# A change to a kernel

A Trainium2 kernel in raw Bass. Each change is traced through the code before it is run; then its result is given, and at the end why.

## The inputs

From the reference program:

~~~python
kernel_name = 'mk_metaformer_d1_conv_nchw256_r4_6d8907'
~~~

The reference program's inputs, by name, type and shape:

~~~text
x: float32 [32, 64, 56, 56]
L0_conv_move1_bias: float32 [64]
L0_conv_w3: float32 [64, 64, 3, 3]
L0_conv_bn1_gamma: float32 [64]
L0_conv_bn1_beta: float32 [64]
L0_conv_bn1_mean: float32 [64]
L0_conv_bn1_var: float32 [64]
L0_conv_prelu1_move: float32 [64]
L0_conv_prelu1_slope: float32 [64]
L0_conv_prelu1_bias: float32 [64]
L0_conv_move2_bias: float32 [64]
L0_conv_w_pw: float32 [64, 64, 1, 1]
L0_conv_bn2_gamma: float32 [64]
L0_conv_bn2_beta: float32 [64]
L0_conv_bn2_mean: float32 [64]
L0_conv_bn2_var: float32 [64]
L0_conv_prelu2_move: float32 [64]
L0_conv_prelu2_slope: float32 [64]
L0_conv_prelu2_bias: float32 [64]
L0_ffn_gate_w: float32 [64, 8]
L0_ffn_gate_b: float32 [8]
L0_ffn_w1: float32 [8, 64, 256]
L0_ffn_b1: float32 [8, 256]
L0_ffn_w2: float32 [8, 256, 64]
L0_ffn_b2: float32 [8, 64]
~~~

## The kernel

This version passes the check below. Parts that the changes do not touch are left out, as marked.

~~~python
import concourse.bass as bass
from concourse import mybir
from contextlib import ExitStack
def metaformer_kernel(nc, x, move1, w3, g1, be1, mu1, va1, pm1, ps1, pb1, move2, w_pw,
                      g2, be2, mu2, va2, pm2, ps2, pb2, gate_w, gate_b, w1, b1, w2, b2, out):
    fp32, bf16 = mybir.dt.float32, mybir.dt.bfloat16
    i32, u32 = mybir.dt.int32, mybir.dt.uint32
    ALU, ACT, AX = mybir.AluOpType, mybir.ActivationFunctionType, mybir.AxisListType
    ds = bass.ds
    IMAGES, C, H, W = x.shape
    E, _, F = w1.shape
    HW = H * W
    PAIRS = IMAGES // 2
    P = 2 * C
    TOKENS = IMAGES * HW
    CAPACITY = -(-5 * TOKENS // (4 * E))
    CHUNK_ROWS = 8
    NCH = H // CHUNK_ROWS
    CW = CHUNK_ROWS * W
    TILES = -(-HW // P)
    LAST = HW - (TILES - 1) * P
    SLOTS = 2 * TILES
    assert 2 * LAST == P
    GROUP = 4
    RGROUP = 3
    NG = -(-TILES // RGROUP)
    ME = 2 * E
    GW = P + 2 * E
    HP, WP = H + 2, W + 2
    TAPS = 9
    XBUF, ZBUF = 4, 3
    GATE, TOKEN, KIND = P, P + 2, P + 3
    ROW = P + 4
    SUPER = 256
    SUB = SUPER // P
    TP = TOKENS // 2
    GROUPS = E * E
    NSUP = (TP + GROUPS * (SUPER - 1)) // SUPER
    BLOCKS0 = (HW + GROUPS * (SUPER - 1)) // SUPER
    BLOCKS1 = -(-HW // SUPER)
    BLOCKS = BLOCKS0 + BLOCKS1 * (PAIRS - 1)
    PACK = 1 << (HW + SUPER).bit_length()
    MID = 128
    assert NSUP - MID <= 256 and PACK * NSUP < 1 << 24
    HC = F // C
    KT = F // P
    WCOLS = F + 2 * KT * C + 2 * KT + 1
    W2_AT, B1_AT, B2_AT = F, F + 2 * KT * C, F + 2 * KT * C + 2 * KT
    RING = 8
    STRIDE = 12
    LOAD_AT, ADD_AT = 87, 90
    GROUPS_AT = (0, 1, 2, 3, 4, 5, 6)
    STORE_AT = (18, 19, 20, 21, 22, 23, 23)
    SIDE = 2 * STRIDE
    ROUNDS = 7
    assert SIDE % RING == 0 and LOAD_AT >= RING + BLOCKS0 - 1
    assert all(LOAD_AT + n * STRIDE - RING >= (HW * (n + 1) + GROUPS * (SUPER - 1)) // SUPER - 1 for n in range(2 * ROUNDS + 1))
    assert LOAD_AT + ROUNDS * SIDE <= NSUP and ADD_AT + ROUNDS * SIDE <= NSUP
    PIECES = (7, 6, 6, 6)
    assert sum(PIECES) == TILES and PIECES[0] * GROUPS + GROUPS <= 512
    FILL_ROW, OPEN_ROW = 32, 64
    KROWS = OPEN_ROW + 1
    piece_at = [sum(PIECES[:q]) for q in range(len(PIECES))]
    NPIECE = len(PIECES)
    EPS_C, EPS_T, EPS_BN = 1e-6, 1e-5, 1e-5
    LIMIT = 10000.0
    last_chunk = [min(((min((g + 1) * RGROUP * P, HW)) - 1) // CW, NCH - 1) for g in range(NG)]
    group_tiles = [list(range(g * RGROUP, min((g + 1) * RGROUP, TILES))) for g in range(NG)]
    assert group_tiles[-1] == [TILES - 1]
    scatters = [len(tiles) for tiles in group_tiles]
    group_slot = [min(c + 2, NCH + 1) for c in last_chunk]
    rows = nc.dram_tensor("pairs_by_group", (BLOCKS * SUPER, ROW), fp32).ap()
    done = nc.dram_tensor("results_by_pair", (TP, P), fp32).ap()
    wtab = nc.dram_tensor("weights_by_group", (GROUPS, P, WCOLS), fp32).ap()
    x2d = nc.dram_tensor("block_output", (PAIRS, P, HW), fp32).ap()
    x_v = x.rearrange("(n i) c h w -> n (i c) (h w)", i=2)
    out_v = out.rearrange("(n i) c h w -> n (i c) (h w)", i=2)
    PJ = 28
    PP = HW // PJ
    NG3 = PJ // GROUP
    done_v = done.rearrange("(n p j) c -> n p (j c)", p=PP, j=PJ)
    ctx = ExitStack()
    with ctx:
        def sb(name, shape, dt=fp32):
            return ctx.enter_context(nc.sbuf_tensor(name, shape, dt))
        def sem(name):
            return ctx.enter_context(nc.semaphore(name))
        taken = {}
        def part_of(t, p, *shape):
            n = 1
            for d in shape:
                n *= d
            at = taken.get(t.name, 0)
            taken[t.name] = at + n
            names = "abc"[:len(shape)]
            dims = {k: d for k, d in zip(names, shape)}
            return t[0:p, at:at + n].rearrange(f"p ({' '.join(names)}) -> p {' '.join(names)}", **dims)
        X = sb("X", [P, XBUF * HW])
        Z = sb("Z", [P, ZBUF * HW])
        S1 = sb("S1", [P, 2, HP, WP], bf16)
        X2 = sb("X2", [P, TILES * P])
        ROWS = sb("ROWS", [P, 2, TILES, ROW])
        SQ = sb("SQ", [P, 2, CW])
# ... lines 104 to 110 left out
        SSQ = sb("SSQ", [P, 2, SLOTS])
        SQR = sb("SQR", [P, 2, RGROUP, P])
        LOGS = sb("LOGS", [P, 2, SLOTS, E])
# ... lines 114 to 117 left out
        rowi, parti, owni = (sb(n, [P, TILES], i32) for n in ("rowi", "parti", "owni"))
        onegroup = sb("onegroup", [P, TILES, GROUPS], bf16)
        rowsel2 = sb("rowsel2", [P, PIECES[0], GROUPS])
        onenew = sb("onenew", [P, TILES, GROUPS], bf16)
        tile_tot2 = sb("tile_tot2", [KROWS, GROUPS], bf16)
        fill, opened, grown, added, upto, jump, every = (
            sb(n, [P, GROUPS]) for n in ("fill", "opened", "grown", "added", "upto", "jump", "every"))
        addi = sb("addi", [P, GROUPS], i32)
        newb = sb("newb", [P, GROUPS], bf16)
        used = sb("used", [P, 1])
        logit = sb("logit", [P, SLOTS, E])
# ... lines 129 to 134 left out
        tile_off = sb("tile_off", [SLOTS, SLOTS, E], bf16)
        idx = sb("idx", [P, 2, TILES], u32)
        base = sb("base", [P, E])
        tokf = sb("tokf", [P, TILES])
        ident = sb("ident", [P, P])
        row_weights = sb("row_weights", [P, GW])
        center, gate = row_weights[:, 0:P], row_weights[:, P:GW]
        pick_var = sb("pick_var", [P, NCH, 2 * NCH])
        pick_bc = sb("pick_bc", [2 * NCH, NCH, P])
        upper = sb("upper", [P, P], bf16)
        ones = sb("ones", [P, P], bf16)
        earlier = sb("earlier", [SLOTS, SLOTS], bf16)
        iota8 = sb("iota8", [P, E])
        earlier2 = sb("earlier2", [KROWS, TILES], bf16)
        at_tile = sb("at_tile", [P, 2 * TILES - 1], bf16)
        gw2 = sb("gw2", [P, E])
        gb = sb("gb", [P, E])
        WB = sb("WB", [P, TAPS + 1, P], bf16)
        W3 = part_of(X2, P, C * TAPS)
        ABSW = part_of(X2, P, C * TAPS)
        SW = part_of(X2, P, TAPS + 1, P)
        WPW = sb("WPW", [P, C])
        ABSP = sb("ABSP", [P, C])
        PARAMS = ("va1", "va2", "g1", "g2", "be1", "be2", "mu1", "mu2",
                  "pm1", "pm2", "pb1", "pb2", "ps1", "ps2", "move1", "move2")
        NPAR = len(PARAMS)
        PROWS = NPAR + E * HC + E
        prow = sb("prow", [PROWS, P])
        par = sb("par", [P, PROWS])
        cst = sb("cst", [P, 32])
        biasrow = sb("biasrow", [KROWS, RGROUP, GW], bf16)
        RT = part_of(X, P, RING, SUB, ROW)
        XT = sb("XT", [P, 2, SUPER])
        HB = part_of(X, P, 2, HC, SUPER)
        WR = part_of(X, P, RING, WCOLS)
        YS = sb("YS", [P, 2, SUPER])
        Y2 = sb("Y2", [P, SUB, P])
        SGN = sb("SGN", [P, SUB, P])
        FINITE = sb("FINITE", [P, SUB, P], i32)
        RES = part_of(X, P, RING, SUB, P)
        PAD = sb("PAD", [P, SUB, ROW])
        BB = sb("BB", [P, E, E, 2 * KT + 1])
        RX = ROWS[:].rearrange("p a k r -> p (a k r)")
        kinds = sb("kinds", [1, NSUP])
        bank = [ctx.enter_context(nc.psum_tensor(f"bank{n}", [P, 512], fp32)) for n in range(8)]
        CEN, VARP, CONV, PW, SPREAD, PRE = bank[0], bank[1], bank[2:4], bank[4], bank[5], bank[7]
        second = [g > 0 and group_slot[g] == group_slot[g - 1] for g in range(NG)]
        ROWP = [PRE if second[g] else bank[6] for g in range(NG)]
        TOT0, SUM0 = SLOTS * E, SLOTS * E + E
        TOT2, SUM2 = SUM0 + E, PIECES[0] * GROUPS
        s_param = sem("param_loaded")
        s_gate = sem("gate_loaded")
        s_w = sem("conv_weights_loaded")
        s_fill = sem("constants_filled")
        s_zero = sem("zeroed")
        s_absw = sem("abs_weights")
        s_sgn = sem("sign_weights")
        s_setp = sem("setup_products")
        s_setstep = sem("setup_step")
        s_setsd = sem("setup_sqrt")
        s_const = sem("channel_constants")
        s_x = [sem("x_even_loaded"), sem("x_odd_loaded")]
        s_cen = sem("centered")
        s_xc = sem("centered_copied")
        s_sq = sem("squared")
        s_vp = sem("variance_partial")
        s_v1 = sem("variance_read")
        s_sd1 = sem("rstd_guess_ready")
        s_nw = sem("newton_step")
        s_r1 = sem("rstd_ready")
        s_bc = sem("rstd_spread")
        s_xn = sem("normalized")
        s_s1 = sem("sign1_ready")
        s_cv = sem("conv_done")
        s_z1 = sem("sum1_ready")
        s_n1 = sem("negative1_ready")
        s_q1 = sem("prelu1_ready")
# ... lines 212 to 256 left out
        s_g = sem("gating_step")
        s_res = sem("result_ready")
        s_back = [sem(f"results_scattered_{k}") for k in range(RING)]
        s_rx = [sem("block_even_loaded"), sem("block_odd_loaded")]
        s_in3 = [sem("tokens_even_loaded"), sem("tokens_odd_loaded")]
# ... lines 262 to 266 left out
        FILLS = 25
        GATE_AT = 3 * P
        VAR_STEP = 3
        ROUTE_AT = (0, 0, 5, 10, 11, 15, 15, 22, 23, 24, 33)
        NROUTE = ROUTE_AT[-1]
        GSTEPS = 4
        def wait(eng, s, count):
            if isinstance(count, int) and count <= 0:
                return
            eng.wait_ge(s, count)
        def wait_apart(eng, s, count):
            wait(eng, s, count)
            if not isinstance(count, int):
                eng.sem_inc(s_past, 1)
        def super_tiles(eng, first, end, one):
            passes = (end - first) // RING
            if passes:
                with eng.Fori(0, passes) as n:
                    for u in range(RING):
                        one(n * RING + (first + u), (first + u) % RING)
            for k in range(first + passes * RING, end):
                one(k, k % RING)
        class Pair:
            def __init__(self, n, odd):
                self.n, self.odd = n, odd
            def x(self, c=0, width=HW):
                return ds((self.n % XBUF) * HW + c, width)
            def z(self, c=0, width=CW):
                return ds((self.n % ZBUF) * HW + c, width)
        def software_pipeline(eng, stage, constants=None):
            def run(i, odd):
                pick = lambda k: Pair(i + k, (odd + k) % 2)
                static = isinstance(i, int)
                ok = lambda k: not static or 0 <= i + k < PAIRS
                stage(*(pick(k) if ok(k) else None for k in (2, 1, 0, -1)))
# ... lines 302 to 311 left out
        def hidden(q):
            return (bank[2][:, 0:SUPER], bank[3][:, 0:SUPER], bank[2][:, SUPER:2 * SUPER], bank[4][:, 0:SUPER])[q]
        def image_bank(odd, g):
            return bank[1] if (odd + g) % 2 == 0 else bank[6]
        def T3(odd):
            w = PJ * P
            return Z[0:PP, odd * w:odd * w + w]
        def centered(c, alone):
            return SPREAD if alone and c % 2 else CEN
        WTAB_DMAS = E * (2 + 2 * KT) + 1
# ... lines 322 to 326 left out
        def _(pool):
            n = [0]
            def step(ins):
                n[0] += 1
                ins.then_inc(s_fill, 1)
            def fence():
                pool.wait_ge(s_fill, n[0])
# ... lines 334 to 365 left out
            step(pool.affine_select(out=earlier2[0:TILES, :], in_=earlier2[0:TILES, :], compare_op=ALU.is_gt, fill=0.0,
                                    base=0, pattern=[[1, TILES]], channel_multiplier=-1))
            step(pool.iota(PAD[:, :, TOKEN].bitcast(i32), pattern=[[0, SUB]], base=TP, channel_multiplier=0))
            assert n[0] == FILLS
            def add_block(p, j):
                wait_apart(pool, s_q2, p.n * NCH + j + 1)
                wait_apart(pool, s_x2s[j], p.n * 16)
                old = next(g for g in range(NG) if last_chunk[g] >= j and (g + 1) * RGROUP * P >= (j + 1) * CW
                           or g == NG - 1)
                wait(pool, s_tr, (p.n - 1) * NG + old + 1)
                pool.tensor_tensor(X2[:, j * CW:(j + 1) * CW], Z[:, p.z(j * CW)], X[:, p.x(j * CW, CW)],
                                   ALU.add).then_inc(s_x2, 1)
            def scatter_tiles(p, first, end):
                for k in range(first, end):
                    m = P if k < TILES - 1 else LAST
                    pool.indirect_dma_start(
                        rows, bass.IndirectOffsetOnAxis(ap=idx[0:m, p.odd, k:k + 1], axis=0),
                        ROWS[0:m, p.odd, k, :], None).then_inc(s_sc[p.odd][k // RGROUP], 16)
            def one_pass(con, rou, sca):
                for c in range(NCH):
                    late, j = (con, c - 1) if c else (rou, NCH - 1)
                    if late:
                        add_block(late, j)
                    if sca:
                        if c == 0:
                            wait_apart(pool, s_rr, sca.n + 1)
                            wait_apart(pool, s_pad, sca.n * (16 * NCH) + 16)
                        scatter_tiles(sca, c * TILES // NCH, (c + 1) * TILES // NCH)
            def run(i, odd):
                pick = lambda k: Pair(i + k, (odd + k) % 2) if not isinstance(i, int) or 0 <= i + k < PAIRS else None
                one_pass(pick(0), pick(-1), pick(-2))
            for i in range(4):
                run(i, i % 2)
            with pool.Fori(0, PAIRS // 2 - 2) as n_i:
                run(n_i * 2 + 4, 0)
                run(n_i * 2 + 5, 1)
            for i in range(PAIRS, PAIRS + 2):
                run(i, i % 2)
            def scatter_super(k, u):
                wait_apart(pool, s_res, k + 1)
                for j in range(SUB):
                    pool.indirect_dma_start(
                        done, bass.IndirectOffsetOnAxis(ap=RT[:, u, j, TOKEN:TOKEN + 1].bitcast(u32), axis=0),
                        RES[:, u, j, :], None, bounds_check=TP - 1, oob_is_err=False,
                    ).then_inc(s_back[u], 16)
            super_tiles(pool, 0, NSUP, scatter_super)
        @block.sync
        def _(sp):
            def load(n, j):
                c = slice(j * CW, (j + 1) * CW)
                sp.dma_start(X[:, Pair(n, n % 2).x(j * CW, CW)], x_v[n, :, c]).then_inc(s_x[n % 2], 16)
            def load_pair(n):
                for j in range(NCH):
                    load(n, j)
            load_pair(0)
            for k, ap in enumerate((va1, va2, g1, g2, be1, be2, mu1, mu2)):
                sp.dma_start(prow[k:k + 1, 0:C], ap.rearrange("(a c) -> a c", a=1)).then_inc(s_param, 16)
            sp.dma_start(prow[NPAR:NPAR + E * HC, 0:C], b1.rearrange("e (q m) -> (e q) m", m=C)).then_inc(s_param, 16)
            sp.dma_start(prow[NPAR + E * HC:PROWS, 0:C], b2).then_inc(s_param, 16)
            for k, ap in enumerate((pm1, pm2, pb1, pb2, ps1, ps2, move1, move2)):
                sp.dma_start(prow[8 + k:9 + k, 0:C], ap.rearrange("(a c) -> a c", a=1)).then_inc(s_param, 16)
            for h in range(2):
                sp.dma_start(gw2[h * C:h * C + C, :], gate_w).then_inc(s_gate, 16)
            sp.dma_start(gb[:, :], gate_b.rearrange("(a e) -> a e", a=1).to_broadcast([P, E])).then_inc(s_gate, 16)
            def load_block(q, odd, j):
                c = slice(odd * HW + j * CW, odd * HW + (j + 1) * CW)
                sp.dma_start(RX[:, c], x2d[ds(q, 1), :, j * CW:(j + 1) * CW].rearrange("a p m -> (a p) m")).then_inc(s_rx[odd], 16)
            load_pair(1)
            for k in (2, 3):
                sp.wait_ge(s_x[k % 2], 16 * NCH)
                load_pair(k)
            def clear_blocks(at, m):
                sp.dma_start(rows[at * SUPER:(at + m) * SUPER, :].rearrange("(b p j) c -> p b (j c)", p=P, j=SUB),
                             PAD[:].rearrange("p j c -> p (j c)").unsqueeze(1).to_broadcast([P, m, SUB * ROW])
                             ).then_inc(s_pad, 16)
            def clear_piece(n, j):
                first, end = (BLOCKS1 * (j + k) // NCH for k in range(2))
                clear_blocks(BLOCKS0 + (n - 1) * BLOCKS1 + first, end - first)
            def store_block(n, j):
                c = slice(j * CW, (j + 1) * CW)
                wait(sp, s_x2, n * NCH + j + 1)
                sp.dma_start(x2d[n, :, c], X2[:, c]).then_inc(s_x2s[j], 16)
            def group_weights(e, j):
                if j == 0:
                    sp.dma_start(wtab[e * E:e * E + E, 0:C, 0:F], w1[e:e + 1].to_broadcast([E, C, F])).then_inc(s_wtab, 16)
                if j == 1:
                    sp.dma_start(wtab[e::E, C:P, 0:F], w1[e:e + 1].to_broadcast([E, C, F])).then_inc(s_wtab, 16)
                if 2 <= j < 2 + 2 * KT:
                    t, h = (j - 2) // 2, j % 2
                    part = w2[e:e + 1, t * P:(t + 1) * P, :].to_broadcast([E, P, C])
                    at = W2_AT + (h * KT + t) * C
                    sp.dma_start(wtab[(slice(e * E, e * E + E), slice(e, GROUPS, E))[h], :, at:at + C], part).then_inc(s_wtab, 16)
            sp.wait_ge(s_fill, FILLS)
            clear_blocks(0, BLOCKS0)
            for n in range(PAIRS):
                for j in range(NCH):
                    store_block(n, j)
                    if n + XBUF < PAIRS:
                        load(n + XBUF, j)
                    if n + 1 < PAIRS:
                        if j == 0:
                            sp.wait_ge(s_pad, 16 + 16 * NCH * n)
                        clear_piece(n + 1, j)
                    if 1 <= n <= E:
                        group_weights(n - 1, j)
                if n == E + 1:
                    sp.wait_ge(s_bb, 1)
                    sp.dma_start(wtab[:, :, B1_AT:WCOLS].rearrange("g p w -> p g w"),
                                 BB[:].rearrange("p a b w -> p (a b) w")).then_inc(s_wtab, 16)
            for k in range(2):
                for g in range(NG):
                    sp.wait_ge(s_sc[k][g], 16 * scatters[g] * (PAIRS // 2))
            first_rows = rows[0:NSUP * SUPER, :].rearrange("(b r) c -> r c b", r=SUPER)
            sp.dma_start(kinds[:, :], first_rows[0, KIND:KIND + 1, :], allow_slow_non_contiguous=True).then_inc(s_kind, 16)
            def load_rows(k, u):
                sp.dma_start(RT[:, u], rows[ds(k * SUPER, SUPER), :].rearrange("(p j) c -> p j c", j=SUB)).then_inc(s_rt[u], 16)
            def load_weights(k, u):
                group = sp.value_load(kinds[0:1, ds(k, 1)].bitcast(i32), min_val=0, max_val=GROUPS - 1)
                sp.dma_start(WR[:, u], wtab[ds(group, 1)].rearrange("a p w -> (a p) w")).then_inc(s_rt[u], 16)
            def super_tile(k, u):
                wait(sp, s_back[u], (k - u) * (16 * SUB // RING))
                load_rows(k, u)
                load_weights(k, u)
            for u in range(RING):
                load_rows(u, u)
            sp.wait_ge(s_wtab, 16 * WTAB_DMAS)
            sp.wait_ge(s_kind, 16)
            for u in range(RING):
                load_weights(u, u)
            for j in range(NCH):
                sp.wait_ge(s_x2s[j], 16 * PAIRS)
                for odd in range(2):
                    load_block(odd, odd, j)
            def load3(q, odd, g):
                if g == 0:
                    wait(sp, s_c3, NG3 * (q - 1))
                w = GROUP * P
                sp.dma_start(T3(odd)[:, g * w:(g + 1) * w],
                             done_v[ds(q, 1), :, g * w:(g + 1) * w].rearrange("a p m -> (a p) m")).then_inc(s_in3[odd], 16)
            def reload(q, odd, j):
                if j == 0:
                    wait(sp, s_out[odd], (q - odd) * (8 * NCH))
                load_block(q, odd, j)
            def store3(q, odd, j):
                if j == 0:
                    wait(sp, s_c3, NG3 * (q + 1))
                c = slice(j * CW, (j + 1) * CW)
                sp.dma_start(out_v[ds(q, 1), :, c].rearrange("a p m -> (a p) m"),
                             RX[:, odd * HW + j * CW:odd * HW + (j + 1) * CW]).then_inc(s_out[odd], 16)
            def two_pairs(i, first=False):
                for r in range(SIDE):
                    k = LOAD_AT + r
                    super_tile(i * SIDE + k, k % RING)
                    for odd in range(2):
                        g = r - odd * STRIDE
                        if 0 <= g < NG3:
                            load3(i * 2 + odd, odd, g)
                            if not first:
                                reload(i * 2 + odd, odd, g)
                        for j in range(NCH):
                            at = STORE_AT[j] + odd * STRIDE
                            if r == at % SIDE and not (first and at >= SIDE):
                                store3(i * 2 + odd - at // SIDE * 2, odd, j)
            super_tiles(sp, RING, LOAD_AT, super_tile)
            two_pairs(0, True)
            with sp.Fori(0, ROUNDS - 1) as i_n:
                two_pairs(i_n + 1)
            q = 2 * ROUNDS
            super_tiles(sp, LOAD_AT + ROUNDS * SIDE, NSUP, super_tile)
            for j in range(NCH):
                load3(q, 0, j)
                reload(q, 0, j)
            for j in range(NCH):
                if STORE_AT[j] + STRIDE >= SIDE:
                    store3(q - 1, 1, j)
            for u in range(RING):
                sp.wait_ge(s_back[u], 16 * SUB * len(range(u, NSUP, RING)))
            for j in range(NCH):
                load3(q + 1, 1, j)
# ... lines 545 to 551 left out
        def _(pe):
            mm = nc.tensor.matmul
            pe.wait_ge(s_fill, FILLS)
            def parameters():
                pe.wait_ge(s_setstep, 1)
                nc.tensor.transpose(PRE[0:P, 0:PROWS], prow[:, :], ident[0:PROWS, 0:PROWS]).then_inc(s_setp, 1)
            def sign_weights():
                pe.wait_ge(s_gate, 48)
                mm(PW[:, GATE_AT:GATE_AT + E], center[:, :], gw2[:, :], start=True, stop=True)
                pe.wait_ge(s_sgn, 4)
                for t0 in range(0, TAPS + 1, GROUP):
                    bk = (CONV[0], CONV[1], PW)[t0 // GROUP]
                    for t in range(t0, min(t0 + GROUP, TAPS + 1)):
                        last = nc.tensor.transpose(bk[:, (t - t0) * P:(t - t0 + 1) * P], SW[:, t, :], ident[:, :])
                    last.then_inc(s_setp, 1)
            def bias_row():
                pe.wait_ge(s_gw, 1)
                mm(PRE[0:KROWS, 0:GW], col(CB).to_broadcast([P, KROWS]), row_weights[:, :],
                   start=True, stop=True).then_inc(s_setp, 1)
            def center_chunk(cen, c, alone):
                wait(pe, s_sq, cen.n * NCH + c - alone)
                mm(centered(c, alone)[:, 0:CW], center[:, :], X[:, cen.x(c * CW, CW)],
                   start=True, stop=True).then_inc(s_cen, 1)
                if alone and c == 3:
                    parameters()
                if alone and c == 4:
                    sign_weights()
                if alone and c == NCH - 1:
                    bias_row()
            def group_piece(p, q):
# ... lines 582 to 584 left out
                if q == 0:
                    mm(PRE[:, SUM2:SUM2 + GROUPS], ones[0:TILES, :], tile_tot2[0:TILES, :], start=True, stop=True)
                mm(PRE[:, 0:n * GROUPS], upper[:, :], onegroup[:, k0:k0 + n, :].rearrange("p k g -> p (k g)"),
                   start=True, stop=False)
                for k in range(n):
                    last = mm(PRE[:, k * GROUPS:(k + 1) * GROUPS],
                              earlier2[:, k0 + k:k0 + k + 1].to_broadcast([KROWS, P]), tile_tot2[:, :],
                              start=False, stop=k == n - 1)
                last.then_inc(s_pq, 1)
            def one_pass(cen, nor, con, rou):
                alone = not (nor or con)
                for c in range(NCH):
# ... lines 597 to 602 left out
                    if con:
                        wait(pe, s_s1, con.n * NCH + min(c + 2, NCH))
                        wait(pe, s_z1, con.n * NCH + c - 1)
                        for t in range(TAPS):
                            dy, dx = t // 3, t % 3
                            last = mm(CONV[(con.odd + c) % 2][:, 0:CW], WB[:, t, :],
                                      S1[:, con.odd, c * CHUNK_ROWS + dy:(c + 1) * CHUNK_ROWS + dy, dx:dx + W],
                                      start=t == 0, stop=t == TAPS - 1)
                        last.then_inc(s_cv, 1)
                    if rou and c == 4:
                        pe.wait_ge(s_oh, rou.n + 1)
                        for e in range(E):
                            last = mm(PRE[0:SLOTS, TOT0 + e:TOT0 + e + 1], onehot[:, :, e], ones[:, 0:1],
                                      start=True, stop=True)
                        last.then_inc(s_tt, 1)
                    if rou and c == 5:
                        pe.wait_ge(s_og, rou.n + 1)
                        pe.wait_ge(s_pb, rou.n + 1)
                        for k in range(TILES):
                            last = mm(PRE[0:TILES, TOT2:TOT2 + GROUPS], at_tile[:, TILES - 1 - k:2 * TILES - 1 - k],
                                      onegroup[:, k, :], start=k == 0, stop=k == TILES - 1)
                        last.then_inc(s_t2, 1)
                    if norm:
                        if c == 1:
# ... lines 627 to 633 left out
                    if for_rows:
                        for g in range(NG):
# ... lines 636 to 648 left out
                            for k in group_tiles[g]:
                                at = k % RGROUP * GW
                                last = mm(ROWP[g][:, at:at + GW], X2[:, k * P:(k + 1) * P],
                                          row_weights[:, :], start=False, stop=k == group_tiles[g][-1])
                            last.then_inc(s_tr, 1)
                    if rou and c in (5, 6):
                        group_piece(rou, 0 if c == 5 else 2)
# ... lines 656 to 673 left out
            PT, YT, YB = bank[0], bank[5], bank[7]
            def super_pass(k, ring, t=True, l1=True, l2=True, back=True):
                if t:
                    u = (ring + 1) % RING
                    wait(pe, s_rt[u], (k + 1 - u) * (32 // RING) + 32)
                    wait_apart(pe, s_xt, k + 1)
                    for d in range(SUB):
                        last = nc.tensor.transpose(PT[:, d * P:(d + 1) * P], RT[:, u, d, 0:P], ident[:, :])
                    last.then_inc(s_pt, 1)
                if l1:
                    wait(pe, s_xt, k + 1)
# ... lines 685 to 690 left out
                if l2:
# ... lines 692 to 695 left out
                    for q in range(HC):
                        h = q % 2
                        at = W2_AT + (h * KT + q // 2) * C
                        last = mm(YT[h * C:h * C + C, 0:SUPER], WR[:, b, at:at + C], HB[:, b % 2, q, :],
                                  start=q < 2, stop=q >= HC - 2)
                    last.then_inc(s_y, 1)
                if back:
                    b = ring % 2
                    wait(pe, s_ys, k - 1)
                    wait_apart(pe, s_g, (k - 3) * GSTEPS + 1)
                    for d in range(SUB):
                        last = nc.tensor.transpose(YB[:, d * P:(d + 1) * P], YS[:, b, d * P:(d + 1) * P], ident[:, :])
                    last.then_inc(s_yb, 1)
            super_pass(-1, -1 % RING, l1=False, l2=False, back=False)
            super_pass(0, 0, l2=False, back=False)
            super_pass(1, 1, back=False)
            def image_group(q, odd, g):
                if g == 0:
                    wait(pe, s_in3[odd], (q - odd) * (8 * NG3) + 16 * NG3)
                wait(pe, s_c3, q * NG3 + g - 1)
                for j in range(GROUP):
                    t = (g * GROUP + j) * P
                    last = nc.tensor.transpose(image_bank(odd, g)[:, j * PP:(j + 1) * PP], T3(odd)[:, t:t + P], ident[0:PP, 0:PP])
                last.then_inc(s_t3, 1)
            super_pass(2, 2)
            super_tiles(pe, 3, ADD_AT, super_pass)
            def two_pairs(i):
                for r in range(SIDE):
                    k = ADD_AT + r
                    super_pass(i * SIDE + k, k % RING)
                    if r % STRIDE in GROUPS_AT:
                        image_group(i * 2 + r // STRIDE, r // STRIDE, GROUPS_AT.index(r % STRIDE))
            two_pairs(0)
            with pe.Fori(0, ROUNDS - 1) as i_n:
                two_pairs(i_n + 1)
            for k in range(ADD_AT + ROUNDS * SIDE, NSUP - 1):
                super_pass(k, k % RING)
            super_pass(NSUP - 1, (NSUP - 1) % RING, t=False)
            super_pass(NSUP, NSUP % RING, t=False, l1=False)
            super_pass(NSUP + 1, (NSUP + 1) % RING, t=False, l1=False, l2=False)
            for q in range(2 * ROUNDS, PAIRS):
                for g in range(NG3):
                    image_group(q, q % 2, g)
        @block.scalar
        def _(act):
            A = nc.scalar.activation
# ... lines 742 to 811 left out
            PT, YT = bank[0], bank[5]
            def super_pass(k, ring, t=True, h=True, y=True):
                if t:
                    b = (ring + 1) % 2
                    wait(act, s_pt, k + 2)
                    wait(act, s_h, HC * k)
                    A(XT[:, b, :], PT[:, 0:SUPER], ACT.Copy).then_inc(s_xt, 1)
                if h:
                    wait(act, s_y, k - 1)
                    for q in (1, 0, 2):
                        wait(act, s_h, HC * k + (2 if q == 1 else HC - 1))
                        at = B1_AT + q % 2 * KT + q // 2
                        last = A(HB[:, ring % 2, q, :], hidden(q), ACT.Relu, bias=WR[:, ring, at:at + 1])
                    last.then_inc(s_ha, 1)
                if y:
                    b = (ring - 1) % RING
                    wait(act, s_y, k)
                    wait_apart(act, s_yb, k - 2)
                    A(YS[:, b % 2, :], YT[:, 0:SUPER], ACT.Identity,
                      bias=WR[:, b, B2_AT:B2_AT + 1]).then_inc(s_ys, 1)
            super_pass(-1, -1 % RING, h=False, y=False)
            super_pass(0, 0, y=False)
            super_pass(1, 1)
            super_pass(2, 2)
            super_tiles(act, 3, NSUP - 1, super_pass)
            super_pass(NSUP - 1, (NSUP - 1) % RING, t=False)
            super_pass(NSUP, NSUP % RING, t=False, h=False)
        @block.vector
        def _(dve):
            V = nc.vector
            n = [0]
            def step(ins):
                n[0] += 1
                ins.then_inc(s_setstep, 1)
                dve.wait_ge(s_setstep, n[0])
            V.memset(SW[:], 0.0).then_inc(s_zero, 1)
            V.memset(S1[:].bitcast(u32), 0)
            V.memset(X2[:, HW:TILES * P], 0.0)
            V.memset(base[:], -1.0)
            V.memset(fill[:], float(SUPER))
            V.memset(opened[:], 0.0)
            V.memset(every[:], 1.0)
# ... lines 854 to 859 left out
            step(V.tensor_scalar(col(TA, 2), prm("va1", 2), EPS_BN, None, ALU.add))
            assert n[0] == VAR_STEP
            dve.wait_ge(s_absw, 2)
            step(V.tensor_reduce(col(ABSM), ABSW[:, :], AX.X, ALU.add))
# ... lines 864 to 896 left out
            def part16(t):
                return t[0:KROWS].rearrange("p a b -> p (a b)")[:, 0:GW]
# ... lines 899 to 910 left out
            for h in range(2):
# ... lines 912 to 914 left out
                V.tensor_copy(BB[b, :, :, KT:2 * KT], first.unsqueeze(1).to_broadcast([C, E, E, KT]))
                last = par[b, NPAR + E * HC:PROWS]
                last = last.unsqueeze(2 - h).to_broadcast([C, E, E])
                ins = V.tensor_copy(BB[b, :, :, 2 * KT], last)
            ins.then_inc(s_bb, 1)
            over = lambda ap, m: ap.unsqueeze(1).to_broadcast([P, SLOTS, m])
            spread = lambda ap: ap.unsqueeze(2).to_broadcast([P, SLOTS, E])
            images = lambda ap: ap.rearrange("p (h k) -> p k h", h=2)
            def route(p, c):
                r = [ROUTE_AT[c]]
                def op(ins, s=None):
                    if s is not None:
                        ins.then_inc(s, 1)
                        return
                    r[0] += 1
                    ins.then_inc(s_route, 1)
                    wait(dve, s_route, p.n * NROUTE + r[0])
# ... lines 932 to 967 left out
                if c == 4:
# ... lines 969 to 976 left out
                    V.tensor_scalar(ROWS[:, p.odd, :, KIND].bitcast(i32), chosen[:], float(E * E + E), None, ALU.add)
                    V.tensor_copy(ROWS[:, p.odd, :, TOKEN].bitcast(u32), tokf[:])
                    V.scalar_tensor_tensor(out=ROWS[:, p.odd, :, GATE:GATE + 2], in0=images(posn[:]), scalar=float(CAPACITY),
                                           in1=images(prob[:]), op0=ALU.is_lt, op1=ALU.mult)
                    V.tensor_scalar(tokf[:], tokf[:], float(HW), None, ALU.add)
                if c == 5:
                    dve.wait_ge(s_t2, p.n + 1)
                    V.tensor_copy(tile_tot2[FILL_ROW:FILL_ROW + 1, :], fill[FILL_ROW:FILL_ROW + 1, :])
                    V.tensor_scalar(tile_tot2[OPEN_ROW:KROWS, :], opened[OPEN_ROW:KROWS, :], -float(MID), None, ALU.add)
                    op(V.tensor_copy(tile_tot2[0:TILES, :], PRE[0:TILES, TOT2:TOT2 + GROUPS]), s_t2c)
                if c >= 6:
                    q = c - 6
                    n, k = PIECES[q], slice(piece_at[q], piece_at[q] + PIECES[q])
                    dve.wait_ge(s_pq, p.n * NPIECE + q + 1)
                    if q == 0:
                        V.tensor_tensor(grown[:], fill[:], PRE[:, SUM2:SUM2 + GROUPS], ALU.add)
                    op(V.tensor_tensor(rowsel2[:, 0:n, :], PRE[:, 0:n * GROUPS].rearrange("p (k g) -> p k g", g=GROUPS),
                                       onegroup[:, k, :], ALU.mult), s_pv)
                    dve.wait_ge(s_pv, p.n * NPIECE + q + 1)
                    op(V.tensor_reduce(rowid[:, k], rowsel2[:, 0:n, :], AX.X, ALU.add))
                    if q == 0:
                        op(V.tensor_scalar(addi[:], grown[:], -1.0, None, ALU.add))
                        op(V.tensor_scalar(addi[:], addi[:], SUPER.bit_length() - 1, None, ALU.arith_shift_right))
                        op(V.tensor_copy(added[:], addi[:]))
                        op(V.tensor_tensor_scan(upto[:], every[:], added[:], used[:, 0:1], ALU.mult, ALU.add))
                        op(V.scalar_tensor_tensor(out=newb[:], in0=upto[:], scalar=-float(MID), in1=added[:],
                                                  op0=ALU.add, op1=ALU.subtract), s_ng)
                        V.scalar_tensor_tensor(out=fill[:], in0=added[:], scalar=-float(SUPER), in1=grown[:],
                                               op0=ALU.mult, op1=ALU.add)
                        V.tensor_copy(used[:], upto[:, GROUPS - 1:GROUPS])
                        op(V.scalar_tensor_tensor(out=jump[:], in0=upto[:], scalar=-1.0, in1=opened[:],
                                                  op0=ALU.add, op1=ALU.subtract))
# ... lines 1009 to 1011 left out
                    if q == 1:
                        dve.wait_ge(s_ng, p.n + 1)
                        op(V.tensor_tensor(onenew[:], onegroup[:], newb[:, :].unsqueeze(1).to_broadcast([P, TILES, GROUPS]),
                                           ALU.mult), s_nb)
                    if q == NPIECE - 1:
# ... lines 1017 to 1023 left out
                        op(V.scalar_tensor_tensor(out=newid[:], in0=newid[:], scalar=float(MID - 1), in1=own[:],
                                                  op0=ALU.add, op1=ALU.subtract))
                        op(V.scalar_tensor_tensor(out=newid[:], in0=part[:], scalar=float(SUPER + 1), in1=newid[:],
                                                  op0=ALU.is_ge, op1=ALU.mult))
                        op(V.tensor_tensor(own[:], own[:], newid[:], ALU.add))
                        op(V.scalar_tensor_tensor(out=part[:], in0=own[:], scalar=float(SUPER), in1=part[:],
                                                  op0=ALU.mult, op1=ALU.add))
                        V.tensor_scalar(idx[:, p.odd, :], part[:], -1.0, None, ALU.add).then_inc(s_rr, 1)
                assert r[0] == ROUTE_AT[c + 1]
            def row_squares(p, g):
                dve.wait_ge(s_st, p.n * NG + g + 1)
                n = len(group_tiles[g])
                V.tensor_reduce(SSQ[:, p.odd, :].rearrange("p (h k) -> p k h", h=2)[:, g * RGROUP:g * RGROUP + n, :],
                                SQR[:, (p.odd * NG + g) % 2, 0:n, :].rearrange("p k (h c) -> p k h c", h=2),
                                AX.X, ALU.add).then_inc(s_ss, 1)
# ... lines 1039 to 1076 left out
                        wait(dve, s_bc, nor.n * NCH)
                        V.scalar_tensor_tensor(out=RSTD1[:, :], in0=RB1[:, :], scalar=-3.0, in1=RA1[:, :],
                                               op0=ALU.add, op1=ALU.mult).then_inc(s_r1, 1)
                    if rou and c in (3, 4, 5):
                        route(rou, {3: 2, 4: 3, 5: 5}[c])
                    if rou and c == 6:
                        route(rou, 8)
                    if late:
                        dve.wait_ge(s_n2, late.n * NCH + j + 1)
                        z = Z[:, late.z(j * CW)]
                        V.scalar_tensor_tensor(out=z, in0=N2[:, j % 2, :], scalar=col(OMS), in1=z,
                                               op0=ALU.mult, op1=ALU.add).then_inc(s_q2, 1)
                    if for_rows:
                        for g in range(NG):
                            if group_slot[g] == rows_slot:
                                row_squares(for_rows, g)
                    if rou and c == 2:
                        route(rou, 1)
                    if rou and c in (4, 5, 6):
                        route(rou, {4: 4, 5: 6, 6: 9}[c])
            software_pipeline(dve, one_pass)
            YB = bank[7]
            def super_pass(k, ring, h=True, fin=True):
                if h:
                    wait(dve, s_h, HC * k + HC)
                    wait(dve, s_y, k - 1)
                    q = HC - 1
                    at = B1_AT + q % 2 * KT + q // 2
                    V.tensor_scalar(HB[:, ring % 2, q, :], hidden(q), WR[:, ring, at:at + 1],
                                    0.0, ALU.add, ALU.max).then_inc(s_hb, 1)
                if fin:
                    u = (ring - 2) % RING
                    g = [0]
                    def gstep(ins, wait=wait):
                        g[0] += 1
                        ins.then_inc(s_g, 1)
                        wait(dve, s_g, (k - 2) * GSTEPS + g[0])
                    wait_apart(dve, s_res, k - 2)
                    wait(dve, s_yb, k - 1)
                    gstep(V.tensor_tensor(Y2[:].rearrange("p j (h c) -> p j h c", h=2),
                                          YB[:, 0:SUB * P].rearrange("p (j h c) -> p j h c", j=SUB, h=2),
                                          RT[:, u, :, GATE:GATE + 2].unsqueeze(3).to_broadcast([P, SUB, 2, C]), ALU.mult))
                    V.tensor_scalar(FINITE[:], Y2[:], 0.0, 0.0, ALU.mult, ALU.is_equal)
                    gstep(V.tensor_scalar(SGN[:], Y2[:], 0.0, None, ALU.is_gt))
                    gstep(V.scalar_tensor_tensor(out=SGN[:], in0=Y2[:], scalar=0.0, in1=SGN[:], op0=ALU.is_lt, op1=ALU.subtract))
                    gstep(V.tensor_scalar(RES[:, u], SGN[:], -LIMIT, None, ALU.mult), wait_apart)
                    V.copy_predicated(RES[:, u], FINITE[:], Y2[:]).then_inc(s_res, 1)
                    assert g[0] == GSTEPS
            def add_group(q, odd, g):
                if g == 0:
                    wait_apart(dve, s_rx[odd], (q - odd) * (8 * NCH) + 16 * NCH)
                wait(dve, s_t3, q * NG3 + g + 1)
                part = RX[:, odd * HW:odd * HW + HW].rearrange("p (t j) -> p j t", j=PJ)[:, g * GROUP:(g + 1) * GROUP, :]
                V.scalar_tensor_tensor(out=part, in0=image_bank(odd, g)[:, 0:GROUP * PP].rearrange("p (j t) -> p j t", t=PP),
                                       scalar=col(CB), in1=part, op0=ALU.add, op1=ALU.add).then_inc(s_c3, 1)
            super_pass(0, 0, fin=False)
            super_pass(1, 1, fin=False)
            super_pass(2, 2)
            super_tiles(dve, 3, ADD_AT, super_pass)
            with dve.Fori(0, ROUNDS) as i_n:
                for r in range(SIDE):
                    k = ADD_AT + r
                    super_pass(i_n * SIDE + k, k % RING)
                    if r % STRIDE in GROUPS_AT:
                        add_group(i_n * 2 + r // STRIDE, r // STRIDE, GROUPS_AT.index(r % STRIDE))
            for k in range(ADD_AT + ROUNDS * SIDE, NSUP + 2):
                super_pass(k, k % RING, h=k < NSUP)
            for q in range(2 * ROUNDS, PAIRS):
                for g in range(NG3):
                    add_group(q, q % 2, g)
_INS = ['x', 'L0_conv_move1_bias', 'L0_conv_w3', 'L0_conv_bn1_gamma', 'L0_conv_bn1_beta', 'L0_conv_bn1_mean',
        'L0_conv_bn1_var', 'L0_conv_prelu1_move', 'L0_conv_prelu1_slope', 'L0_conv_prelu1_bias', 'L0_conv_move2_bias',
        'L0_conv_w_pw', 'L0_conv_bn2_gamma', 'L0_conv_bn2_beta', 'L0_conv_bn2_mean', 'L0_conv_bn2_var',
        'L0_conv_prelu2_move', 'L0_conv_prelu2_slope', 'L0_conv_prelu2_bias', 'L0_ffn_gate_w', 'L0_ffn_gate_b',
        'L0_ffn_w1', 'L0_ffn_b1', 'L0_ffn_w2', 'L0_ffn_b2']
def kernel(**inputs):
    import numpy as _np
    import concourse.bacc as _bacc
    from concourse import mybir as _mybir
    from concourse.bass_utils import run_bass_kernel_spmd as _run
    nc = _bacc.Bacc("TRN2", target_bir_lowering=False, num_devices=1)
    arrays, args = {}, []
    for name in _INS:
        a = _np.ascontiguousarray(inputs[name])
        arrays[f"in_{name}_dram"] = a
        args.append(nc.dram_tensor(f"in_{name}_dram", a.shape, _mybir.dt.from_np(a.dtype), kind="ExternalInput").ap())
    shape = inputs['x'].shape
    args.append(nc.dram_tensor("out_0_dram", shape, _mybir.dt.float32, kind="ExternalOutput").ap())
# ... lines 1165 to 1168 left out
~~~

## The check

Each version is built for the chip and then run in the instruction-level simulator with its race detector on. The run must end, and the outputs must be finite and agree with the reference within bounds. A version can fail by a data race, a semaphore race, a deadlock, NaN or inf, wrong values, a read of memory that it has not written, or a refusal by the build. The simulator fills memory that was never written with NaN and refuses most reads of bytes that still belong to an earlier tile. The race detector takes semaphore waits and drains, with what follows from them, as order. Queue order serves between TensorE's matmuls and transposes, except in the row-tile case below; on another engine it does not order a compute instruction's write after an earlier compute instruction's read, whatever the distance. It also counts as data races, when nothing orders them, two engines on one PSUM bank and 32-partition quadrant, reads included; two matmuls from different row tiles of one tiling mode into one bank and quadrant; and two Pool instructions in which different Q7 cores both read or both write the same 16 partitions, the cores being counted from each operand's start partition. A wait on an engine's compute instruction covers its earlier compute instructions. Most reads of SBUF or PSUM bytes last written under another tensor's name are refused, padding included.

## Change 1, to the kernel above

~~~diff
--- before.py
+++ after.py
@@ -48,13 +48,13 @@
     W2_AT, B1_AT, B2_AT = F, F + 2 * KT * C, F + 2 * KT * C + 2 * KT
     RING = 8
     STRIDE = 12
-    LOAD_AT, ADD_AT = 87, 90
-    GROUPS_AT = (0, 1, 2, 3, 4, 5, 6)
+    LOAD_AT, ADD_AT, LAG = 91, 91, 13
+    GROUPS_AT = (4, 5, 6, 7, 8, 9, 10)
     STORE_AT = (18, 19, 20, 21, 22, 23, 23)
     SIDE = 2 * STRIDE
     ROUNDS = 7
-    assert SIDE % RING == 0 and LOAD_AT >= RING + BLOCKS0 - 1
-    assert all(LOAD_AT + n * STRIDE - RING >= (HW * (n + 1) + GROUPS * (SUPER - 1)) // SUPER - 1 for n in range(2 * ROUNDS + 1))
+    assert SIDE % RING == 0 and LOAD_AT >= LAG + BLOCKS0 - 1
+    assert all(LOAD_AT + n * STRIDE - LAG >= (HW * (n + 1) + GROUPS * (SUPER - 1)) // SUPER - 1 for n in range(2 * ROUNDS + 1))
     assert LOAD_AT + ROUNDS * SIDE <= NSUP and ADD_AT + ROUNDS * SIDE <= NSUP
     PIECES = (7, 6, 6, 6)
     assert sum(PIECES) == TILES and PIECES[0] * GROUPS + GROUPS <= 512
@@ -170,6 +170,7 @@
         YS = sb("YS", [P, 2, SUPER])
         Y2 = sb("Y2", [P, SUB, P])
         SGN = sb("SGN", [P, SUB, P])
+        PAIRNO = sb("PAIRNO", [P, RING, SUB], u32)
         FINITE = sb("FINITE", [P, SUB, P], i32)
         RES = part_of(X, P, RING, SUB, P)
         PAD = sb("PAD", [P, SUB, ROW])
@@ -405,7 +406,7 @@
                 wait_apart(pool, s_res, k + 1)
                 for j in range(SUB):
                     pool.indirect_dma_start(
-                        done, bass.IndirectOffsetOnAxis(ap=RT[:, u, j, TOKEN:TOKEN + 1].bitcast(u32), axis=0),
+                        done, bass.IndirectOffsetOnAxis(ap=PAIRNO[:, u, j:j + 1], axis=0),
                         RES[:, u, j, :], None, bounds_check=TP - 1, oob_is_err=False,
                     ).then_inc(s_back[u], 16)
             super_tiles(pool, 0, NSUP, scatter_super)
@@ -483,9 +484,13 @@
                 group = sp.value_load(kinds[0:1, ds(k, 1)].bitcast(i32), min_val=0, max_val=GROUPS - 1)
                 sp.dma_start(WR[:, u], wtab[ds(group, 1)].rearrange("a p w -> (a p) w")).then_inc(s_rt[u], 16)
             def super_tile(k, u):
-                wait(sp, s_back[u], (k - u) * (16 * SUB // RING))
+                wait_apart(sp, s_res, k - RING + 1)
                 load_rows(k, u)
                 load_weights(k, u)
+            def results_back(q, odd):
+                last = LOAD_AT - LAG + odd * STRIDE
+                for u in range(RING):
+                    wait_apart(sp, s_back[u], (q - odd) * (SIDE * 16 * SUB // RING // 2) + ((last - u) // RING + 1) * (16 * SUB))
             for u in range(RING):
                 load_rows(u, u)
             sp.wait_ge(s_wtab, 16 * WTAB_DMAS)
@@ -498,6 +503,7 @@
                     load_block(odd, odd, j)
             def load3(q, odd, g):
                 if g == 0:
+                    results_back(q, odd)
                     wait(sp, s_c3, NG3 * (q - 1))
                 w = GROUP * P
                 sp.dma_start(T3(odd)[:, g * w:(g + 1) * w],
@@ -1112,10 +1118,12 @@
                         ins.then_inc(s_g, 1)
                         wait(dve, s_g, (k - 2) * GSTEPS + g[0])
                     wait_apart(dve, s_res, k - 2)
+                    wait_apart(dve, s_back[u], (k - 2 - u) * (16 * SUB // RING))
                     wait(dve, s_yb, k - 1)
                     gstep(V.tensor_tensor(Y2[:].rearrange("p j (h c) -> p j h c", h=2),
                                           YB[:, 0:SUB * P].rearrange("p (j h c) -> p j h c", j=SUB, h=2),
                                           RT[:, u, :, GATE:GATE + 2].unsqueeze(3).to_broadcast([P, SUB, 2, C]), ALU.mult))
+                    V.tensor_copy(PAIRNO[:, u, :], RT[:, u, :, TOKEN].bitcast(u32))
                     V.tensor_scalar(FINITE[:], Y2[:], 0.0, 0.0, ALU.mult, ALU.is_equal)
                     gstep(V.tensor_scalar(SGN[:], Y2[:], 0.0, None, ALU.is_gt))
                     gstep(V.scalar_tensor_tensor(out=SGN[:], in0=Y2[:], scalar=0.0, in1=SGN[:], op0=ALU.is_lt, op1=ALU.subtract))
~~~

### Trace

1. The hunks, in order:
   - Constants: `LOAD_AT, ADD_AT` go from 87, 90 to 91, 91. `LAG = 13` is new, `GROUPS_AT` shifts by 4, and two asserts use `LAG` for `RING`.
   - New SBUF tensor `PAIRNO`, [P, RING, SUB] u32.
   - Pool `scatter_super`: offsets come from `PAIRNO[:, u, j:j + 1]` instead of `RT[..TOKEN..]`.
   - SP `super_tile`: waits on `s_res` at `k - RING + 1` instead of `s_back[u]`. New `results_back` waits on all eight `s_back`.
   - SP `load3`: calls `results_back` at `g == 0`.
   - DVE `super_pass`: new wait on `s_back[u]` and new `tensor_copy` into `PAIRNO`.

2. Sizes. `PIECES` sums to 25, so TILES = 25. With P = 128 and `2 * LAST == P`, HW = 24·128 + 64 = 3136, NCH = 7 and SUB = 2. SP finishes with `q = 2 * ROUNDS` = 14 and `q + 1` = 15, so PAIRS = 16 and TP = 50176. `PIECES[0] * GROUPS + GROUPS <= 512` gives GROUPS ≤ 64. The old assert `87 + 168 <= NSUP` needs NSUP ≥ 255; E = 7 gives (50176 + 49·255)//256 = 244, too small. So E = 8, GROUPS = 64 and NSUP = (50176 + 16320)//256 = 259. The tiles are 0..258, and BLOCKS0 = 19456//256 = 76.

3. Do the asserts hold at build time?
   - `LOAD_AT >= LAG + BLOCKS0 - 1`: 91 ≥ 88.
   - The family is 78 + 12n against (3136(n+1) + 16320)//256 − 1. At n = 0 it is 78 ≥ 75, at n = 12 it is 222 ≥ 222, at n = 13 it is 234 ≥ 234, at n = 14 it is 246 ≥ 246.
   - `LOAD_AT + ROUNDS * SIDE <= NSUP`: 91 + 168 = 259 ≤ 259, and the same for `ADD_AT`.

   All hold, the last two with no slack.

4. `PAIRNO`: legal, and written before it is read? The copy is u32 to u32 in SBUF. The Trainium skill page on VectorE says integers pass through fp32 and are exact below 2^24; indices reach at most 50176. The write precedes `copy_predicated(...).then_inc(s_res, 1)` on DVE. Pool waits `s_res` at k + 1, and a wait on an engine's compute instruction covers its earlier compute instructions, so the scatter reads finished data. The RT source is ordered too: DVE waits `s_yb`, behind PE's wait on `s_rt[u]`. The tensor adds 64 bytes per partition.

5. Does DVE overwrite `PAIRNO[:, u]` or `RES[:, u]` under a scatter still reading them? `wait_apart(dve, s_back[u], (k - 2 - u) * (16 * SUB // RING))` comes first. For tile 0 the count is 0 and it is skipped. For tile 8 (k = 10, u = 0) it is 32, both scatters of tile 0. For tile 251 (u = 3) it is 248·4 = 992 = 31 tiles. The next scatter in that slot is issued only after this wait and `s_res`, so no later increment can meet the count early. Those bytes are safe.

6. Can SP reload RT or WR while tile k − 8 is still using them? `s_res` at k − 7 means DVE finished tile k − 8. That lies behind the RT gate read and the `PAIRNO` copy, and behind `s_yb`, which lies behind `s_ys` (ACT's last WR read) and `s_y` (PE's WR reads). Pool no longer reads RT. Tile 8 waits for `s_res` ≥ 1, which is enough.

7. Are the `results_back` counts right? For q = 0, last = 78 and u = 0 gives (78//8 + 1)·32 = 320, tiles 0..72 of the slot. Each two pairs add 2·48 = 96 = three tiles in each slot, matching 24/8. For q = 15, last reaches 258; u = 2 gives 672 + 12·32 = 1056 = 33 tiles (2, 10, …, 258). All are reachable. By step 5 no slot can run ahead of its count. The definition of `s_past` is left out, so its use from SP is not judged.

8. Do the shifted groups cause a circular wait in the middle? Pair 0's `load3` is issued at k = 91..97, its groups run at 95..101 and its stores at SP's k = 109..114. At k = 101 PE needs tile 102 loaded, which SP has issued by then. Pair 2's first load, at SP's k = 115, waits `s_c3` ≥ 7, reached at k = 101. Pair 1's groups run at 107..113 and its stores from k = 121 (r = 6 of the next round). No cycle appears there.

9. The last trips, with `ADD_AT` = 91. SP's rounds cover k = 91..258 and the tail `super_tiles(sp, 259, 259, ...)` is empty, which suits the load side. DVE's rounds also end at k = 258; the tail is k = 259, 260 with `h` false, which drains tiles 257 and 258. ACT stops its general passes at 257 and then uses `t=False` for 258.

10. PE is different. Its `two_pairs` calls `super_pass(i * SIDE + k, k % RING)` with the default `t=True`. At i = 6, r = 23 the index is 144 + 114 = 258, with ring = 114 % 8 = 2. Is that pass allowed to transpose a next tile? The `t` branch handles tile k + 1 = 259, which does not exist. With `ADD_AT` at 90 the last such pass was 257 and prepared tile 258; `super_pass(NSUP - 1, ..., t=False)` then took 258.

11. Could PE's wait nevertheless pass? There u = 3 and `wait(pe, s_rt[u], (k + 1 - u) * (32 // RING) + 32)` is 256·4 + 32 = 1056. Each tile of slot 3 adds 32 (rows and weights). Slot 3 holds tiles 3, 11, …, 251: 32 tiles, total 1024. No printed DMA adds more; SP has no tile 259. PE therefore stays at 1056 for ever, before the `l1`, `l2` and `back` parts of pass 258.

12. Consequences. Tile 258's hidden product is never issued, so ACT's pass 258 and DVE's `h` wait for `s_h` without end. Tile 258's result never reaches `s_res`, Pool stops, and SP sticks at the final `s_back` totals. Had PE passed, the duplicate pass 258 in the tail would have followed; it is never reached. The left-out parts of `super_pass` come after this wait and cannot release it.

13. Weighing: the new buffer and moved waits are ordered by steps 4 to 7 and the build asserts hold. The hang of step 11 is met on every schedule near the end of the third phase. Nothing found earlier would race or give wrong numbers first. The forecast is that the run never ends, with PE waiting for a load of a tile past the last.

Verdict before the run: it deadlocks (chance of passing: 3 in 100).

### Result

The version deadlocked.

~~~text
DeadlockException: Deadlock detected!
simulate(): machine quiescent with 8 timeline(s) still parked — deadlock:
  The program has branches, so an instruction said to be still to come may never run.
  Core 0: PE is stuck at I-7761 (RegisterAlu, just before kernel.py:687): super_rows_loaded_3 (Sem187) is 1024 and must be >= 1056. Everything found on this core that adds to it has run; SP I-3266 (DMACopy, kernel.py:485) is the last in program order.
  Core 0: DVE is stuck at I-13236 (EventSemaphore, just before kernel.py:1111): hidden_done (Sem197) is 1032 and must be >= 1036. PE I-6961 (Matmult, kernel.py:695) adds 1 on each pass of its loop, and PE is stuck in that loop at I-7761; 99 more instructions would add to it.
  Core 0: PL is stuck at I-1116 (RegisterMove, just before kernel.py:408): result_ready (Sem204) is 256 and must be >= 257. DVE I-12448 (CopyPredicated, kernel.py:1131) adds 1 on each pass of its loop, and DVE is stuck in that loop at I-13236; 25 more instructions would add to it.
  Core 0: SP is stuck at I-3553 (EventSemaphore, just after kernel.py:519): results_scattered_0 (Sem205) is 1024 and must be >= 1056. PL I-1117 (DMACopy, kernel.py:408) would add 16, but comes 1 instruction after I-1116, where PL is stuck; 1 more instruction would add to it.
  Core 0: ACT is stuck at I-9842 (Activation, kernel.py:830): hidden_done (Sem197) is 1032 and must be >= 1034. PE I-6961 (Matmult, kernel.py:695) adds 1 o
~~~

## Trying a fix

Steps 10 and 11 found it. PE at I-7761 wants `s_rt[3]` (Sem187) at 1056 for tile 259, but slot 3's 32 tiles give 1024. `ADD_AT = 91` set it off. PE's rounds must end at pass 257, so 90 is needed, with `GROUPS_AT` one later.

~~~diff
--- before.py
+++ after.py
@@ -49,6 +49,6 @@
     RING = 8
     STRIDE = 12
-    LOAD_AT, ADD_AT, LAG = 91, 91, 13
-    GROUPS_AT = (4, 5, 6, 7, 8, 9, 10)
+    LOAD_AT, ADD_AT, LAG = 91, 90, 13
+    GROUPS_AT = (5, 6, 7, 8, 9, 10, 11)
     STORE_AT = (18, 19, 20, 21, 22, 23, 23)
     SIDE = 2 * STRIDE
@@ -56,5 +56,5 @@
     assert SIDE % RING == 0 and LOAD_AT >= LAG + BLOCKS0 - 1
     assert all(LOAD_AT + n * STRIDE - LAG >= (HW * (n + 1) + GROUPS * (SUPER - 1)) // SUPER - 1 for n in range(2 * ROUNDS + 1))
-    assert LOAD_AT + ROUNDS * SIDE <= NSUP and ADD_AT + ROUNDS * SIDE <= NSUP
+    assert LOAD_AT + ROUNDS * SIDE <= NSUP and ADD_AT + ROUNDS * SIDE < NSUP
     PIECES = (7, 6, 6, 6)
     assert sum(PIECES) == TILES and PIECES[0] * GROUPS + GROUPS <= 512
~~~

PE's rounds now end at pass 257, which prepares tile 258, and the `t=False` pass takes 258 once. DVE's tail becomes 258, 259, 260. Pair 0's groups stay at passes 95 to 101, and slot 11 is still below `STRIDE`. SP's loads end at 258 as before. The remaining risk is a race on `s_back`, `PAIRNO` or `done` that the hang hid, or the left-out `s_past`; the recounted waits speak against the first. Chance of passing: 87 in 100.

The patched version passed the check.

The patched version passed, so the hang is gone and no fault hidden behind it showed; it was not run on a chip. The patch cures the fault and keeps the whole idea of the change. "so 90 is needed" is too strong: PE needs `ADD_AT` at most 90 with these rounds, or pass 258 taken out of the loop, so that it runs once and with `t=False`. The shift of `GROUPS_AT` only keeps the group passes where they were; no run tested it, or the tightened assert, alone.

## Why change 1 failed

The deciding rule is in the code: a pass with `t=True` needs a next tile, so `super_pass(NSUP - 1, ..., t=False)` must be the only pass 258. Before the change, `ADD_AT` = 90 ended the rounds at 257; the assert with `<=` did not protect this.

A chip would hang too: no instruction adds the missing 32, and the Trainium skill's page on hangs lists unsatisfiable semaphore waits as a cause.

The trace in hindsight. The forecast was right. Steps 10 and 11 decided it, and both hold.

Step 12's chain is confirmed. The messages add that the result of tile 256 is missing too, since DVE's pass 258 stops at its `h` part before it finishes that tile.

The patched version keeps `PAIRNO`, `results_back` and the moved waits, so the orderings argued in steps 4 to 7 survive the check. It also raises no fault from step 7's open question about `wait_apart` on SP. Step 8's group passes 95..101 are the same there.

To carry over. When the start of a fixed-length round loop moves in a software pipeline, compute the last index on every engine and check any pass that prepares the next tile: an assert with `<=` can allow a pass that waits for a tile past the end.
